# A change to a kernel

A Trainium2 kernel in raw Bass. Each change is traced through the code before it is run; then its result is given, and at the end why.

## The inputs

From the reference program:

~~~python
kernel_name = 'mk_xattn_ffn_d2_seqx_r8_d7d098'
~~~

The reference program's inputs, by name, type and shape:

~~~text
x: float32 [8, 128, 512]
ctx_4096: float32 [8, 128, 512]
mask_1x1xSxS2_ff0: float32 [1, 1, 128, 128]
mask_BxSxS2_bk0: bool [8, 128, 128]
L0_xattn_Wq: float32 [4096, 512]
L0_xattn_Wk: float32 [1024, 512]
L0_xattn_Wv: float32 [1024, 512]
L0_xattn_Wo: float32 [512, 4096]
L0_xattn_q_norm_w: float32 [128]
L0_xattn_k_norm_w: float32 [128]
L0_ffn_A_w: float32 [512, 512]
L0_ffn_B_w: float32 [512, 512]
L0_ffn_Wq_w: float32 [16, 512]
L0_ffn_keys: float32 [64, 16]
L1_xattn_position_bias: float32 [32, 128, 128]
L1_xattn_ln_weight: float32 [512]
L1_xattn_w_q: float32 [4096, 512]
L1_xattn_w_k: float32 [4096, 512]
L1_xattn_w_v: float32 [4096, 512]
L1_xattn_w_out: float32 [512, 4096]
L1_ffn_w1: int32 [5504, 64]
L1_ffn_s1: float32 [11008]
L1_ffn_w2: int32 [5504, 64]
L1_ffn_s2: float32 [11008]
L1_ffn_w3: int32 [5504, 64]
L1_ffn_s3: float32 [11008]
~~~

## The kernel

This version passes the check below. Parts that the changes do not touch are left out, as marked.

~~~python
from contextlib import ExitStack
import concourse.bass as bass
from concourse import mybir
F32 = mybir.dt.float32
F32R = mybir.dt.float32r
I32 = mybir.dt.int32
U8 = mybir.dt.uint8
ALU = mybir.AluOpType
ACT = mybir.ActivationFunctionType
AX = mybir.AxisListType
P = 128
D = 512
KT = D // P
NB = 8
TOK = NB * P
HALF = TOK // 2
H = 32
KVH = 8
GH = H // KVH
GROUPS = H // GH
NE, RANK, RD = 64, 8, 16
HID = 1376
HT = -(-HID // P)
# ... lines 24 to 27 left out
class Chunks:
    def __init__(self, before, pattern, times=1):
# ... lines 30 to 41 left out
    def low(self, t, i):
# ... lines 43 to 50 left out
):
# ... lines 52 to 60 left out
    with ExitStack() as top:
# ... lines 62 to 139 left out
        with ExitStack() as s:
            pk = alloc(s, "pk", [P, 3, D], I32)
            ps = alloc(s, "ps", [P, 3, D])
            sh = alloc(s, "sh", [P, 3, D], I32)
            dq = alloc(s, "dq", [P, 3, D])
            w_g = alloc(s, "w_g", [P, 2, 2, D], F32R)
            w_u = alloc(s, "w_u", [P, 2, 2, D], F32R)
            w_d = alloc(s, "w_d", [P, 2, 2, D], F32R)
            h_t = alloc(s, "h_t", [P, 2, 2, TOK], F32R)
            sl = alloc(s, "sl", [P, 2, HALF])
            hf = alloc(s, "hf", [P, 2, HALF])
        bank = top.enter_context(nc.psum_tensor("bank", [P, 8, 512], F32))
# ... lines 152 to 157 left out
        ln_sems = [{n: sem(f"ln{i}_{n}") for n in ("stats", "aggr", "eps", "rstd", "nmr", "xn", "tr", "high", "low")} for i in range(4)]
# ... lines 159 to 175 left out
        pk_loaded = [sem(f"packed_loaded{i}") for i in range(3)]
        unpacked, scaled, f1_high, f1_low, ab_mm, silu_done, h_done, h_high, h_low, f1_mm, f1_added = (
            sem("f1_" + n) for n in ("unpacked", "scaled", "high", "low", "ab_mm", "silu", "h", "h_high", "h_low", "mm", "added"))
        stored = sem("stored")
        block = top.enter_context(nc.Block())
        def wait_low(eng, chunks, t, i):
            kind, n = chunks.low(t, i)
            eng.wait_ge(w_low_p if kind == "P" else w_low_d, n)
        def wait_lows(eng, chunks, t, first, last):
            for kind in "PD":
                own = [i for i in range(first, last + 1) if chunks.pattern[i] == kind]
                if own:
                    wait_low(eng, chunks, t, own[-1])
        def load(sp, chunks, t, i, src):
            r = i - RAW
            if isinstance(t, int) and chunks.c0 + t * chunks.n + r < 0:
                pass
            elif r >= 0:
                wait_low(sp, chunks, t, r)
            else:
                before, tb, ib = owner(chunks, t, r)
                wait_low(sp, before, tb, ib)
            sp.dma_start(raw[:, chunks.slot(i), :], src).then_inc(raw_loaded[chunks.slot(i)], 16)
        order = [kv_c, q0_c, l0_c, l0e_c, f0_c, l1_c, l1e_c]
        def owner(chunks, t, r):
            if not isinstance(t, int) or t > 0:
# ... lines 202 to 208 left out
            at = b.n * b.times + r
            return b, at // b.n, at % b.n
        def high(act, chunks, t, i, dst):
            act.wait_ge(raw_loaded[chunks.slot(i)], chunks.loaded(t, i))
            act.activation(dst, raw[:, chunks.slot(i), :], ACT.Copy).then_inc(w_high, 1)
        def low(eng, chunks, t, i, dst, dst_high):
            eng.wait_ge(w_high, chunks.high(t, i))
            eng.tensor_tensor(dst, raw[:, chunks.slot(i), :], dst_high.bitcast(F32), ALU.subtract).then_inc(
                w_low_p if chunks.pattern[i] == "P" else w_low_d, 1)
        def product(pe, dst, terms, first=True, final=True, before=None):
            n = len(terms)
            for k, ((lh, ll), (rh, rl)) in enumerate(terms):
                if before:
                    before(k)
                pe.matmul(dst, lh, rh, start=(first and k == 0), stop=False)
                pe.matmul(dst, lh, rl, start=False, stop=False)
                last = pe.matmul(dst, ll, rh, start=False, stop=(final and k == n - 1))
            return last
        def xn_tile(b):
            return [(xn_t[:, 0, kt, b * P:(b + 1) * P], xn_t[:, 1, kt, b * P:(b + 1) * P]) for kt in range(KT)]
        def xn_half(f):
            return [(xn_t[:, 0, kt, f * HALF:(f + 1) * HALF], xn_t[:, 1, kt, f * HALF:(f + 1) * HALF]) for kt in range(KT)]
        def ctx_tile(b):
            return [(wide[:, 0, kt, b * P:(b + 1) * P], wide[:, 1, kt, b * P:(b + 1) * P]) for kt in range(KT)]
# ... lines 233 to 238 left out
        def transposes(pe, dst, src):
            for k in range(4):
                last = pe.transpose(bank[:, dst, k * P:(k + 1) * P], src[:, k * P:(k + 1) * P], ident[:, :])
            return last
        LN_BANKS = ((4, 5), (6, 7), (2, 3), (2, 3))
        def ln_stats(dve, i, b):
            L = ln_sems[i]
# ... lines 246 to 251 left out
        def ln_rstd(pool, i, f):
            L = ln_sems[i]
            pool.wait_ge(L["eps"], f + 1)
            pool.tensor_tensor(rs[:, 4 * f:4 * f + 4], ve[:, 4 * f:4 * f + 4], minus_half[:, 0:4], ALU.pow).then_inc(L["rstd"], 1)
        def ln_nmr(dve, i, f):
            L = ln_sems[i]
            dve.wait_ge(L["rstd"], f + 1)
            dve.scalar_tensor_tensor(nmr[:, 4 * f:4 * f + 4], mv[:, 4 * f:4 * f + 4, 0], -1.0, rs[:, 4 * f:4 * f + 4],
                                     ALU.mult, ALU.mult).then_inc(L["nmr"], 1)
        def ln_apply(act, i, b):
            L = ln_sems[i]
            act.wait_ge(L["nmr"], b // 4 + 1)
            if b >= 2:
                act.wait_ge(L["tr"], b - 1)
            act.activation(xn[:, b % 2, :], x[:, b, :], ACT.Identity, bias=nmr[:, b:b + 1], scale=rs[:, b:b + 1]).then_inc(L["xn"], 1)
        def ln_transpose(pe, i, b, src=None, ready=None):
            L = ln_sems[i]
            pe.wait_ge(ready or L["xn"], b + 1)
            if b >= 2:
                pe.wait_ge(L["low"], b - 1)
            transposes(pe, LN_BANKS[i][b % 2], (src or xn)[:, b % 2, :]).then_inc(L["tr"], 1)
        def ln_high(act, i, b):
            L = ln_sems[i]
            act.wait_ge(L["tr"], b + 1)
            act.activation(xn_t[:, 0, :, b * P:(b + 1) * P], heads4(bank[:, LN_BANKS[i][b % 2], :]), ACT.Copy).then_inc(L["high"], 1)
        def ln_low(dve, i, b):
            L = ln_sems[i]
            dve.wait_ge(L["high"], b + 1)
            dve.tensor_tensor(xn_t[:, 1, :, b * P:(b + 1) * P], heads4(bank[:, LN_BANKS[i][b % 2], :]),
                              xn_t[:, 0, :, b * P:(b + 1) * P].bitcast(F32), ALU.subtract).then_inc(L["low"], 1)
        def kv_slot(m, part, kt):
            return (w_o0 if m % 2 == 0 else kv_w1)[:, part, kt, :]
# ... lines 284 to 287 left out
        def kv_dst(i, part):
            what, m, kt = kv_what(i)
            return wide[:, part, kt, m * HALF:(m + 1) * HALF] if what == "ctx" else kv_slot(m, part, kt)
        def kv_src(i):
            what, m, kt = kv_what(i)
            return ctx_t[m, kt] if what == "ctx" else (l0_k if m < 2 else l0_v)[m % 2, kt]
        def kv_free(eng, i):
            if i == 16:
                eng.wait_ge(kv_mm, 8)
            if i == 20:
                eng.wait_ge(kv_mm, 16)
        def wq_slot(par, part, kt):
            if isinstance(par, int):
                return wide[:, part, kt, par * D:(par + 1) * D]
            return wide[:, part, kt, bass.ds(par * D, D)]
        L0_ITEMS = [("q", 0, 0), ("o", 0, 1), ("o", 1, 1), ("o", 2, 2), ("o", 3, 2), ("q", 1, 3), ("q", 2, 4), ("q", 3, 5)]
        def l0_items(g, b, last):
            if last:
                return [(l0e_c, 0, k, "o", k) for k, bb in enumerate((1, 1, 2, 2)) if bb == b]
            return [(l0_c, g, k, what, piece) for k, (what, piece, bb) in enumerate(L0_ITEMS) if bb == b]
        def l0_dst(g, what, piece, part):
            return w_o0[:, part, piece, :] if what == "o" else wq_slot((g + 1) % 2, part, piece)
        def l0_free(eng, g, b, what, piece):
            first = isinstance(g, int) and g == 0
            if what == "o" and piece == 0:
                if first:
                    eng.wait_ge(kv_mm, 32)
                else:
                    eng.wait_ge(o_mm, 8 * g)
        def f0_dst(i, part):
# ... lines 318 to 325 left out
            if F0_X <= i < F0_Q:
                return wide[:, part, i - F0_X, 0:HALF]
            if F0_Y <= i < F0_Q1:
                return wide[:, part, i - F0_Y, HALF:TOK]
# ... lines 330 to 345 left out
        def f0_free(eng, i):
            if i == F0_A:
                eng.wait_ge(q_mm, 56)
            if i == F0_B:
                eng.wait_ge(q_mm, 64)
            if i == F0_K:
                eng.wait_ge(o_mm, 64)
            if i == F0_X:
                eng.wait_ge(z_mm, NB)
            if i == F0_Y:
                eng.wait_ge(f0_mm, NB)
        F0_EARLY = {3: (F0_R, F0_A), 4: (F0_A + 1, F0_A + 2), 5: (F0_A + 3,), 6: (F0_B, F0_B + 1), 7: (F0_B + 2, F0_B + 3)}
        def l1_items(g, j, last):
            if last:
                return [(l1e_c, 0, L1E[(j, w)], w) for w in "oqk" if (j, w) in L1E]
            return [(l1_c, g, 4 * j + k, w) for k, w in enumerate("oqkv")]
# ... lines 362 to 369 left out
        def l1_src(g, j, what):
            n = 4 * g + j
            if what == "v":
                return l1_v[bass.ds(g + 1, 1), j].rearrange("a p n -> (a p) n")
            w, k = {"q": (l1_q, n + 2), "k": (l1_k, n + 2), "o": (l1_o, n)}[what]
            return w[k] if isinstance(k, int) else w[bass.ds(k, 1)].rearrange("a p n -> (a p) n")
        def l1_free(eng, g, j, what):
            if what == "q":
                eng.wait_ge(k1_mm, 8 * g + 2 * j + 2)
            if what == "o" and not (isinstance(g, int) and g == 0 and j < 2):
                eng.wait_ge(o1_mm, 16 * g + 8 * (j // 2))
            if what == "v" and j == 0:
                eng.wait_ge(v1_mm, 8 * g + 8)
        def groups(eng, body):
            body(0, True, False)
# ... lines 385 to 390 stand in the diff
                load(sp, kv_c, 0, i, kv_src(i))
                if i == 11:
                    for b in range(NB):
                        sp.dma_start(x[:, b, :], x_in[b]).then_inc(x_loaded, 16)
            for i in range(4):
                load(sp, q0_c, 0, i, l0_q[0, i])
            def group(g, first, last):
                for b in range(NB):
                    for chunks, t, i, what, piece in l0_items(g, b, last):
                        if what == "o":
                            h = GH * g + piece
                            src = l0_o[h] if isinstance(h, int) else l0_o[bass.ds(h, 1)].rearrange("a p n -> (a p) n")
                        else:
                            src = l0_q[g + 1, piece] if isinstance(g, int) else l0_q[bass.ds(g + 1, 1), piece].rearrange("a p n -> (a p) n")
                        load(sp, chunks, t, i, src)
            groups(sp, group)
            for i in range(f0_c.n):
                load(sp, f0_c, 0, i, f0_src(i))
                if i == F0_K:
                    sp.wait_ge(o_mm, 64)
                    sp.dma_start(lnw[:, :], ln_w.partition_broadcast(P)).then_inc(lnw_loaded, 16)
            sp.wait_ge(ln_sems[2]["tr"], NB)
            for h in range(2):
                sp.dma_start(b_sb[:, h, :], bias[h]).then_inc(bias_loaded[h], 16)
            def group1(g, first, last):
                for j in range(GH):
                    for chunks, t, i, what in l1_items(g, j, last):
                        load(sp, chunks, t, i, l1_src(g, j, what))
                    if not (last and j >= 2):
                        n = 4 * g + j
                        src = bias[n + 2] if isinstance(n, int) else bias[bass.ds(n + 2, 1)].rearrange("a p n -> (a p) n")
                        sp.wait_ge(s1_biased, 2 * n + 2)
                        sp.dma_start(b_sb[:, j % 2, :], src).then_inc(bias_loaded[j % 2], 16)
# ... lines 424 to 435 stand in the diff
            sp.wait_ge(stored, 16 * NB)
        @block.gpsimd
        def _(pool):
            pool.memset(minus_half[:, :], -0.5).then_inc(ones_set, 1)
            pool.memset(ident[:, :], 0.0).then_inc(ident_set, 1)
            pool.wait_ge(ident_set, 1)
            pool.affine_select(out=ident[:, :], in_=ident[:, :], compare_op=ALU.not_equal, fill=1.0, base=0,
                               pattern=[[-1, P]], channel_multiplier=1).then_inc(ident_set, 1)
            pool.wait_ge(ones_set, 1)
            at = {0: range(0, 12), 1: range(12, 16), 9: range(16, 20), 17: range(20, 24)}
            for i in range(24):
                for c in at.get(i, ()):
                    if kv_c.pattern[c] == "P":
                        low(pool, kv_c, 0, c, kv_dst(c, 1), kv_dst(c, 0))
# ... lines 450 to 457 left out
            for c in range(4):
                if q0_c.pattern[c] == "P":
                    low(pool, q0_c, 0, c, wq_slot(0, 1, c), wq_slot(0, 0, c))
            def square(s, b):
                pool.wait_ge(q_out, s + 1)
                if not (isinstance(s, int) and s == 0):
                    pool.wait_ge(q_sum, s)
                pool.tensor_tensor(q_sq[:, :], q_raw[:, b % 2, :], q_raw[:, b % 2, :], ALU.mult).then_inc(q_squared, 1)
            def normalise(s, b):
                pool.wait_ge(q_eps, s + 1)
                if not (isinstance(s, int) and s == 0):
# ... lines 469 to 476 left out
            def group(g, first, last):
                for b in range(NB):
# ... lines 479 to 483 left out
                    for chunks, t, i, what, piece in l0_items(g, b, last):
                        if chunks.pattern[i] == "P":
                            low(pool, chunks, t, i, l0_dst(g, what, piece, 1), l0_dst(g, what, piece, 0))
                    if last:
                        for i in F0_EARLY.get(b, ()):
                            low(pool, f0_c, 0, i, f0_dst(i, 1), f0_dst(i, 0))
# ... lines 490 to 492 left out
            def low0(first, last):
                for i in range(first, last):
                    low(pool, f0_c, 0, i, f0_dst(i, 1), f0_dst(i, 0))
# ... lines 496 to 500 left out
            def residual(f):
                for b in range(4 * f, 4 * f + 4):
                    pool.wait_ge(ln_sems[2]["xn"], b + 1)
# ... lines 504 to 506 left out
            rms(0)
            ln_rstd(pool, 2, 1)
            residual(0)
            rms(1)
            low0(F0_Y, F0_Q1)
            residual(1)
            low0(F0_Q1, F0_N)
            def group1(g, first, last):
                for j in range(GH):
# ... lines 516 to 532 stand in the diff
                             (shr[:, :], shift_r), (keys[:, :], f0_keys)):
                act.dma_start(dst, src).then_inc(small_loaded, 16)
            def kv_high(i):
                kv_free(act, i)
                high(act, kv_c, 0, i, kv_dst(i, 0))
            for i in range(12):
                kv_high(i)
            ahead = {1: range(12, 16), 9: range(16, 20), 17: range(20, 24)}
            for i in range(32):
# ... lines 542 to 545 left out
                if m < 2:
                    if i >= 4:
                        act.wait_ge(kt_mm, i - 3)
                    act.activation(k_raw[:, i % 4, :], bank[:, i % 2, :], ACT.Copy)
# ... lines 550 to 552 left out
                else:
                    act.activation(v0[:, b, (m - 2) * D:(m - 1) * D], bank[:, i % 2, :], ACT.Copy).then_inc(kv_out, 1)
                if 20 <= i < 20 + NB:
                    ln_apply(act, 0, i - 20)
                if 22 <= i < 22 + NB:
                    ln_high(act, 0, i - 22)
# ... lines 559 to 562 left out
            def q_evac(s, b):
                act.wait_ge(q_mm, s + 1)
                if not (isinstance(s, int) and s < 2):
                    act.wait_ge(qt_mm, s - 1)
                act.activation(q_raw[:, b % 2, :], bank[:, 0, :], ACT.Copy).then_inc(q_out, 1)
            q_evac(0, 0)
            q_evac(1, 1)
            def pt_evac(s):
                act.wait_ge(pt_mm, s + 1)
                if not (isinstance(s, int) and s == 0):
                    act.wait_ge(pv_mm, s)
                act.activation(p_t0[:, :], bank[:, 3, :], ACT.Copy).then_inc(pt_out, 1)
            def ot_evac(s, b):
                act.wait_ge(pv_mm, s + 1)
                if not (isinstance(s, int) and s < 2):
                    act.wait_ge(o_mm, s - 1)
                act.activation(o_t0[:, b % 2, 0, :], bank[:, 5, :], ACT.Copy).then_inc(ot_high, 1)
# ... lines 580 to 586 left out
            def group(g, first, last):
                for b in range(NB):
                    s = NB * g + b
                    head = first and b == 0
# ... lines 591 to 607 left out
                    if last:
                        for i in F0_EARLY.get(b, ()):
                            high0(i)
                        if b == 7:
                            ln_apply(act, 1, 0)
                            ln_apply(act, 1, 1)
            groups(act, group)
            s = NB * GROUPS
            ln_high(act, 1, 0)
            ln_high(act, 1, 1)
            pt_evac(s - 1)
            ln_apply(act, 1, 2)
            ln_apply(act, 1, 3)
            ln_high(act, 1, 2)
            ln_high(act, 1, 3)
            ot_evac(s - 1, 1)
            def r_evac(f):
                act.wait_ge(r_mm, f + 1)
                act.activation(qr[:, f * HALF:(f + 1) * HALF], bank[0:RD, 3, :], ACT.Copy).then_inc(r_out, 1)
            def z_evac(b):
                act.wait_ge(z_mm, b + 1)
                act.activation(z[:, b, :], bank[:, b % 2, :], ACT.Copy).then_inc(z_out, 1)
            ln_apply(act, 1, 4)
            ln_apply(act, 1, 5)
# ... lines 632 to 634 left out
            for b in (4, 5):
                ln_high(act, 1, b)
                ln_apply(act, 1, b + 2)
                z_evac(b - 2)
            ln_high(act, 1, 6)
            ln_high(act, 1, 7)
# ... lines 641 to 648 left out
            for b in range(NB):
# ... lines 650 to 652 left out
                act.activation(z_t[:, b % 2, 0, :], bank[:, 4 + b % 2, :], ACT.Copy).then_inc(zt_high, 1)
                if b == 0:
                    high0(F0_Q)
            def squares(f):
                act.wait_ge(ln_sems[2]["nmr"], f + 1)
                for b in range(4 * f, 4 * f + 4):
                    if b >= 1:
                        act.wait_ge(ln2_ss, b)
                    act.activation(rep1[:, :, :].rearrange("p b e -> p (b e)"), x[:, b, :], ACT.Square, bias=nmr[:, b:b + 1],
                                   scale=rs[:, b:b + 1], accum_out=hs[:, b:b + 1]).then_inc(ln2_ss, 1)
            def apply2(b):
# ... lines 664 to 666 left out
                ln_apply(act, 2, b)
            def qk_evac(n, j, k):
                act.wait_ge(q1_mm if k < 2 else k1_mm, 2 * n + k % 2 + 1)
                dst = (q_t1 if k < 2 else k_t1)[:, j % 2, (k % 2) * HALF:(k % 2 + 1) * HALF]
                act.activation(dst, bank[:, k % 2, :], ACT.Copy).then_inc(q1_out if k < 2 else k1_out, 1)
            def v_evac(g, b):
                act.wait_ge(v1_mm, 8 * g + b + 1)
                act.activation(v1[:, b, :], bank[:, 6 + b % 2, :], ACT.Copy).then_inc(v1_out, 1)
# ... lines 675 to 678 left out
            for b in range(4):
                v_evac(0, b)
                ln_high(act, 2, b)
# ... lines 682 to 689 left out
            for b in range(4, NB):
                v_evac(0, b)
                ln_high(act, 2, b)
# ... lines 693 to 698 left out
            def group1(g, first, last):
                for j in range(GH):
                    n = 4 * g + j
                    head0 = first and j == 0
                    end = last and j == GH - 1
# ... lines 704 to 709 left out
                    for f in range(2):
# ... lines 711 to 717 left out
                        if not end:
# ... lines 719 to 721 left out
                    for f in range(2):
# ... lines 723 to 725 left out
                        act.activation(p_t1[:, f, :], bank[:, 4, :], ACT.Copy).then_inc(pt1_out, 1)
                        if not end:
                            qk_evac(n + 1, j + 1, 2 + f)
                        act.wait_ge(pv1_mm, 2 * n + f + 1)
                        if not (first and j < 2):
                            act.wait_ge(o1_mm, 16 * g + 8 * (j // 2))
                        act.activation(o_t1[:, j % 2, 0, f * HALF:(f + 1) * HALF], bank[:, 5, :], ACT.Copy).then_inc(ot1_high, 1)
                        if f == 0:
                            item(1)
                    item(2)
                    item(3)
                    if j == GH - 1 and not last:
# ... lines 738 to 787 stand in the diff
                if chunks.pattern[i] == "D":
                    low(dve, chunks, t, i, dst(1), dst(0))
            for i in range(12):
                lows(kv_c, 0, i, lambda q: kv_dst(i, q))
            dve.wait_ge(small_loaded, 16 * 7)
            dve.scalar_tensor_tensor(qk_w[:, :], qn_w[:, :], float(P) ** 0.5, kn_w[:, :], ALU.mult, ALU.mult).then_inc(qk_w_set, 1)
            dve.wait_ge(qk_w_set, 1)
            for i in range(20):
                if i < 16:
# ... lines 797 to 809 left out
                if 3 <= i < 19:
# ... lines 811 to 813 left out
                    dst = k_t[:, :].rearrange("p (g t) -> p g t", g=KVH)[:, 4 * m:4 * m + 4, b * P:(b + 1) * P]
                    dve.tensor_scalar(dst, heads4(bank[:, 2, :]), qk_w[:, 0:1], None, ALU.mult).then_inc(kt_out, 1)
# ... lines 816 to 818 left out
            ln_nmr(dve, 0, 0)
            ln_nmr(dve, 0, 1)
# ... lines 821 to 824 left out
            def q_sums(s):
                dve.wait_ge(q_squared, s + 1)
                if not (isinstance(s, int) and s == 0):
# ... lines 828 to 830 left out
                if not (isinstance(s, int) and s == 0):
                    dve.wait_ge(q_rstd, s)
                dve.tensor_scalar(sc0[:, 3, :], sc0[:, 7, :], EPS * P, None, ALU.add).then_inc(q_eps, 1)
            def qt_evac(s):
                dve.wait_ge(qt_mm, s + 1)
                if not (isinstance(s, int) and s == 0):
# ... lines 837 to 844 left out
            def ot_lo(s, b):
                dve.wait_ge(ot_high, s + 1)
                dve.tensor_tensor(o_t0[:, b % 2, 1, :], bank[:, 5, :], o_t0[:, b % 2, 0, :].bitcast(F32), ALU.subtract).then_inc(ot_low, 1)
            def w_lows(g, b, last):
                for chunks, t, i, what, piece in l0_items(g, b, last):
                    if chunks.pattern[i] == "D":
                        low(dve, chunks, t, i, l0_dst(g, what, piece, 1), l0_dst(g, what, piece, 0))
            def group(g, first, last):
                for b in range(NB):
                    s = NB * g + b
                    head = first and b == 0
# ... lines 856 to 861 left out
                    if not (first and b < 2):
                        dve.wait_ge(pv_mm, s - 1)
                    src = v0[:, b, g * P:(g + 1) * P] if isinstance(g, int) else v0[:, b, bass.ds(g * P, P)]
                    dve.tensor_copy(v_st[:, b % 2, :], src).then_inc(v_staged, 1)
                    if b == 2:
                        w_lows(g, b, last)
                    if not (first and b < 3):
                        if not (first and b == 3):
# ... lines 870 to 888 left out
                    if last and b == 6:
                        ln_nmr(dve, 1, 0)
# ... lines 891 to 904 left out
            ln_nmr(dve, 1, 1)
# ... lines 906 to 915 left out
            dve.tensor_tensor(gate[:, :, :], scr[:, :, :], top1[:, :, 0:1].broadcast_to([P, NB, NE]), ALU.subtract).then_inc(sub_done, 1)
# ... lines 917 to 940 left out
            for b in range(NB):
# ... lines 942 to 944 left out
                dve.tensor_tensor(z_t[:, b % 2, 1, :], bank[:, 4 + b % 2, :], z_t[:, b % 2, 0, :].bitcast(F32), ALU.subtract).then_inc(zt_low, 1)
# ... lines 946 to 949 left out
                if b == 5:
                    ln_nmr(dve, 2, 0)
# ... lines 952 to 954 left out
            def weighted(b):
                dve.wait_ge(ln_sems[2]["xn"], b + 1)
                dve.wait_ge(ln2_rr, b // 4 + 1)
                if b >= 2:
                    dve.wait_ge(ln_sems[2]["tr"], b - 1)
# ... lines 960 to 964 left out
            ln_nmr(dve, 2, 1)
            for b in range(4):
                ln_low(dve, 2, b)
                if b < 2:
                    weighted(b + 2)
            rms(1)
            weighted(4)
            weighted(5)
            for b in range(4, NB):
# ... lines 974 to 983 stand in the diff
                else:
                    for c in range(4):
                        a = sh[:, k, :].rearrange("p (a c) -> p a c", c=4)[:, :, c]
# ... lines 987 to 996 stand in the diff
            dve.tensor_scalar(m1[:, :, :], m1u[:, :, :], -1.0, -MASKED, ALU.add, ALU.mult).then_inc(mask_set, 1)
            dve.wait_ge(mask_set, 1)
            def group1(g, first, last):
                for j in range(GH):
                    n = 4 * g + j
                    head0 = first and j == 0
                    par = j % 2
                    for f in range(2):
                        k = 2 * n + f
                        dve.wait_ge(s1_mm, k + 1)
                        if f == 0:
                            dve.wait_ge(bias_loaded[par], 16 * ((GH // 2) * g + j // 2 + 1))
                        if not head0:
                            dve.wait_ge(p1_exp, k - 1)
                        dve.tensor_tensor(sm1[:, f], bank[:, 2 + f, :].rearrange("p (b n) -> p b n", b=4), repeat(b_sb[:, par, :], 4),
# ... lines 1012 to 1015 left out
                        dve.tensor_reduce(nmx1[:, f], sm1[:, f], AX.X, ALU.max, negate=True).then_inc(s1_max, 1)
                        dve.wait_ge(s1_max, k + 1)
                        dve.tensor_scalar(nmx1[:, f], nmx1[:, f], -MAX_FLOOR, None, ALU.min).then_inc(s1_floor, 1)
                    for f in range(2):
                        k = 2 * n + f
                        dve.wait_ge(p1_exp, k + 1)
                        dve.tensor_scalar(inv1[:, f], sum1[:, f], 1e-30, None, ALU.max).then_inc(p1_guard, 1)
                        dve.wait_ge(p1_guard, k + 1)
                        dve.reciprocal(inv1[:, f], inv1[:, f]).then_inc(p1_inv, 1)
# ... lines 1025 to 1038 stand in the diff
                        if not (first and j == 1):
                            dve.wait_ge(x1_added, u - 7)
                        elif b == 0:
                            dve.wait_ge(ln2_res, NB)
                        dve.tensor_tensor(x[:, b, :], bank[:, 6 + b % 2, :], x[:, b, :], ALU.add).then_inc(x1_added, 1)
                        if last and j == 3:
                            dve.wait_ge(x1_added, u + 1)
                            ln_stats(dve, 3, b)
# ... lines 1047 to 1084 stand in the diff
            for i in range(32):
                m, b = i // 8, i % 8
                before = None
                if i == 0:
                    before = lambda kt: wait_lows(pe, kv_c, 0, 2 * kt, 2 * kt + 1)
                elif i == 4:
                    before = lambda kt: wait_lows(pe, kv_c, 0, 8 + kt, 8 + kt)
                elif b == 0:
                    before = lambda kt: wait_lows(pe, kv_c, 0, 8 + 4 * m + kt, 8 + 4 * m + kt)
                if i >= 2:
                    pe.wait_ge(kv_out, i - 1)
                product(pe, bank[:, i % 2, :], [(l, (kv_slot(m, 0, kt), kv_slot(m, 1, kt))) for kt, l in enumerate(ctx_tile(b))],
# ... lines 1097 to 1105 left out
            def q_mms(s, b, par, before):
                if not (isinstance(s, int) and s == 0):
                    pe.wait_ge(q_out, s)
                product(pe, bank[:, 0, :], [(l, (wq_slot(par, 0, kt), wq_slot(par, 1, kt))) for kt, l in enumerate(xn_tile(b % NB))],
                        before=before).then_inc(q_mm, 1)
            def q_transposes(s, b):
                pe.wait_ge(q_hat, s + 1)
                if not (isinstance(s, int) and s == 0):
                    pe.wait_ge(qt_out, s)
                transposes(pe, 2, q_raw[:, b % 2, :]).then_inc(qt_mm, 1)
            pe.wait_ge(ln_sems[0]["low"], NB)
            pe.wait_ge(kt_out, 16)
            q_mms(0, 0, 0, lambda kt: wait_lows(pe, q0_c, 0, kt, kt))
            q_mms(1, 1, 0, None)
            q_transposes(0, 0)
            def pt(s):
                pe.wait_ge(p_norm, s + 1)
                if not (isinstance(s, int) and s == 0):
                    pe.wait_ge(pt_out, s)
                transposes(pe, 3, p0[:, :, :].rearrange("p h n -> p (h n)")).then_inc(pt_mm, 1)
            def pv(s, b):
                pe.wait_ge(pt_out, s + 1)
                pe.wait_ge(v_staged, s + 1)
                if not (isinstance(s, int) and s == 0):
                    pe.wait_ge(ot_low, s)
                pe.matmul(bank[:, 5, :], v_st[:, b % 2, :], p_t0[:, :], start=True, stop=True).then_inc(pv_mm, 1)
            def project(s, b, before=None):
                pe.wait_ge(ot_low, s + 1)
                if not (isinstance(s, int) and s == 0):
                    pe.wait_ge(x_added, s)
                product(pe, bank[:, 1, :], [((o_t0[:, b % 2, 0, h * P:(h + 1) * P], o_t0[:, b % 2, 1, h * P:(h + 1) * P]),
                                             (w_o0[:, 0, h, :], w_o0[:, 1, h, :])) for h in range(GH)], before=before).then_inc(o_mm, 1)
            def group(g, first, last):
                for b in range(NB):
                    s = NB * g + b
                    head = first and b == 0
# ... lines 1142 to 1144 left out
                    at = g * TOK + b * P
                    rhs = k_t[:, at:at + P] if isinstance(at, int) else k_t[:, bass.ds(at, P)]
# ... lines 1147 to 1151 left out
                    if not (last and b >= 6):
                        if b < 6:
                            q_mms(s + 2, b + 2, g % 2, None)
                        else:
                            need = (lambda kt: wait_lows(pe, l0_c, g, 4 + kt if kt else 0, 4 + kt if kt else 0)) if b == 6 else None
# ... lines 1157 to 1161 left out
                    if not (first and b < 2):
# ... lines 1163 to 1178 left out
            def router(f):
                pe.wait_ge(ln_sems[1]["low"], 4 * f + 4)
# ... lines 1181 to 1184 left out
                terms = [((w_r[:, 0, kt * P:(kt + 1) * P], w_r[:, 1, kt * P:(kt + 1) * P]), r) for kt, r in enumerate(xn_half(f))]
                product(pe, bank[:, 3, :], terms).then_inc(r_mm, 1)
            def experts(b):
# ... lines 1188 to 1193 left out
                product(pe, bank[:, b % 2, :], [(l, (wide[:, 0, kt, 0:D], wide[:, 1, kt, 0:D])) for kt, l in enumerate(xn_tile(b))]).then_inc(z_mm, 1)
# ... lines 1195 to 1219 left out
            for b in range(NB):
# ... lines 1221 to 1223 left out
                terms = [((z_t[:, b % 2, 0, kt * P:(kt + 1) * P], z_t[:, b % 2, 1, kt * P:(kt + 1) * P]),
                          (wide[:, 0, kt, D:2 * D], wide[:, 1, kt, D:2 * D])) for kt in range(KT)]
                product(pe, bank[:, 6 + b % 2, :], terms).then_inc(f0_mm, 1)
                if b + 2 < NB:
                    zt(b + 2)
            def qk(n, j, k, pieces=range(KT)):
                w = (w_q1 if k < 2 else w_k1)[:, j % 2]
                f = k % 2
                if pieces[0] == 0 and not (isinstance(n, int) and n == 0):
# ... lines 1233 to 1236 left out
                tokens = xn_half(f) if k < 2 else [
                    (wide[:, 0, kt, f * HALF:(f + 1) * HALF], wide[:, 1, kt, f * HALF:(f + 1) * HALF]) for kt in range(KT)]
                mm = product(pe, bank[:, f, :], [((w[:, 0, kt * P:(kt + 1) * P], w[:, 1, kt * P:(kt + 1) * P]), tokens[kt]) for kt in pieces],
                             first=pieces[0] == 0, final=pieces[-1] == KT - 1)
                if pieces[-1] == KT - 1:
                    mm.then_inc(q1_mm if k < 2 else k1_mm, 1)
            def values(g, b, first):
                if first:
# ... lines 1245 to 1250 left out
                product(pe, bank[:, 6 + b % 2, :], [(l, (w_v1[:, 0, kt, :], w_v1[:, 1, kt, :])) for kt, l in enumerate(ctx_tile(b))]
# ... lines 1252 to 1263 left out
            pe.wait_ge(ln_sems[2]["low"], 4)
            pe.wait_ge(k1_out, 1)
            qk(0, 0, 0)
            pe.wait_ge(ln_sems[2]["low"], NB)
            pe.wait_ge(k1_out, 2)
            qk(0, 0, 1)
            def group1(g, first, last):
                for j in range(GH):
                    n = 4 * g + j
                    head0 = first and j == 0
                    end = last and j == GH - 1
                    for f in range(2):
# ... lines 1276 to 1279 left out
                        elif f == 0:
                            pe.wait_ge(ln_sems[2]["low"], NB)
                        for b in range(4):
                            at = (4 * f + b) * P
                            mm = pe.matmul(bank[:, 2 + f, b * P:(b + 1) * P], q_t1[:, j % 2, at:at + P], k_t1[:, j % 2, at:at + P],
                                           start=True, stop=True)
                        mm.then_inc(s1_mm, 1)
                    if not end:
                        if first and j == 0:
# ... lines 1289 to 1298 left out
                    for f in range(2):
# ... lines 1300 to 1303 left out
                        if not end:
# ... lines 1305 to 1322 left out
                    for b in range(NB if j % 2 else 0):
                        pe.wait_ge(ot1_low, 2 * n + b // 4 + 1)
                        u = 16 * g + 8 * (j // 2) + b
                        if not (first and j == 1 and b < 2):
                            pe.wait_ge(x1_added, u - 1)
                        if j == 1 and b < 2:
                            pe.wait_ge(v1_out, 8 * g + 8)
                        terms = [((o_t1[:, h, 0, b * P:(b + 1) * P], o_t1[:, h, 1, b * P:(b + 1) * P]), (w_o1[:, h, 0, :], w_o1[:, h, 1, :]))
                                 for h in range(2)]
                        product(pe, bank[:, 6 + b % 2, :], terms).then_inc(o1_mm, 1)
                    if j == GH - 1 and not last:
                        wait_lows(pe, l1_c, g, 15, 15)
                        for b in range(NB):
                            values(g + 1, b, False)
# ... lines 1337 to 1368 stand in the diff
    from concourse.bass_utils import run_bass_kernel_spmd
    a = {k: np.asarray(v) for k, v in inputs.items()}
    def columns(w):
        return w.reshape(-1, D, KT, P).transpose(0, 2, 3, 1)
    def heads(w):
        return w.reshape(-1, P, KT, P).transpose(0, 3, 2, 1).reshape(-1, P, D)
    def outs(w):
        return w.reshape(D, -1, P).transpose(1, 2, 0)
    def filled(w, rows):
# ... lines 1378 to 1382 left out
    hidden = HT * P
    gate_up = {}
    for n in ("1", "3"):
        gate_up["p" + n] = heads(filled(both(a["L1_ffn_w" + n]).reshape(HID, D), hidden))
        gate_up["s" + n] = heads(filled(np.repeat(a["L1_ffn_s" + n], 64).reshape(HID, D), hidden))
    down_p = filled(both(a["L1_ffn_w2"]).reshape(D, HID).T, hidden).reshape(HT, P, D)
    down_s = filled(np.repeat(a["L1_ffn_s2"], 64).reshape(D, HID).T, hidden).reshape(HT, P, D)
    lower = (np.arange(P)[:, None] + HID * np.arange(4)[None, :]) % P >= 64
    arrays = {
# ... lines 1392 to 1394 left out
        "ctx_t": a["ctx_4096"].reshape(2, HALF, KT, P).transpose(0, 2, 3, 1),
# ... lines 1396 to 1403 left out
        "f1_p1": gate_up["p1"], "f1_s1": gate_up["s1"], "f1_p3": gate_up["p3"], "f1_s3": gate_up["s3"],
# ... lines 1405 to 1416 left out
~~~

## The check

Each version is built for the chip and then run in the instruction-level simulator with its race detector on. The run must end, and the outputs must be finite and agree with the reference within bounds. A version can fail by a data race, a semaphore race, a deadlock, NaN or inf, wrong values, a read of memory that it has not written, or a refusal by the build. The simulator fills memory that was never written with NaN and refuses most reads of bytes that still belong to an earlier tile.

## Change 1, to the kernel above

~~~diff
--- before.py
+++ after.py
@@ -385,6 +385,14 @@
             with eng.Fori(1, GROUPS - 1) as g:
                 body(g, False, False)
             body(GROUPS - 1, False, True)
+        def tiles(eng, body):
+            for t in range(3):
+                body(t, t % 2)
+            with eng.Fori(1, (HT - 3) // 2) as i:
+                body(i * 2 + 1, 1)
+                body(i * 2 + 2, 0)
+            for t in range(HT - 2, HT + 1):
+                body(t, t % 2)
         @block.sync
         def _(sp):
             for i in range(kv_c.n):
@@ -424,12 +432,16 @@
             groups(sp, group1)
             sp.wait_ge(k1_mm, 2 * H)
             sp.wait_ge(v1_mm, NB * GROUPS)
-            for t in range(HT):
+            def packed(t, first=False):
                 for k, (p, s_) in enumerate(((f1_p1, f1_s1), (f1_p3, f1_s3), (f1_p2, f1_s2))):
-                    if t >= 1:
+                    if not first:
                         sp.wait_ge(scaled, 3 * (t - 1) + k + 1)
-                    sp.dma_start(pk[:, k, :], p[t]).then_inc(pk_loaded[k], 16)
-                    sp.dma_start(ps[:, k, :], s_[t]).then_inc(pk_loaded[k], 16)
+                    for dst, src in ((pk, p), (ps, s_)):
+                        at = src[t] if isinstance(t, int) else src[bass.ds(t, 1)].rearrange("a p n -> (a p) n")
+                        sp.dma_start(dst[:, k, :], at).then_inc(pk_loaded[k], 16)
+            packed(0, True)
+            with sp.Fori(1, HT) as t:
+                packed(t)
             for b in range(NB):
                 sp.wait_ge(f1_added, NB * (HT - 1) + b + 1)
                 sp.dma_start(out[b], x[:, b, :]).then_inc(stored, 16)
@@ -516,17 +528,18 @@
                     for chunks, t, i, what in l1_items(g, j, last):
                         low(pool, chunks, t, i, l1_dst(j, what, 1), l1_dst(j, what, 0))
             groups(pool, group1)
-            def low1(t, k, dst):
+            def low1(t, par, k, dst):
                 pool.wait_ge(f1_high, 3 * t + k + 1)
-                pool.tensor_tensor(dst[:, t % 2, 1, :], dq[:, k, :], dst[:, t % 2, 0, :].bitcast(F32), ALU.subtract).then_inc(f1_low, 1)
-            low1(0, 0, w_g)
+                pool.tensor_tensor(dst[:, par, 1, :], dq[:, k, :], dst[:, par, 0, :].bitcast(F32), ALU.subtract).then_inc(f1_low, 1)
+            low1(0, 0, 0, w_g)
             ln_rstd(pool, 3, 0)
-            low1(0, 1, w_u)
-            low1(0, 2, w_d)
             ln_rstd(pool, 3, 1)
-            for t in range(1, HT):
+            low1(0, 0, 1, w_u)
+            low1(0, 0, 2, w_d)
+            def tile(t, par):
                 for k, w in enumerate((w_g, w_u, w_d)):
-                    low1(t, k, w)
+                    low1(t + 1, 1 - par, k, w)
+            tiles(pool, tile)
         @block.scalar
         def _(act):
             for dst, src in ((m0[:, :], mask0), (qn_w[:, :], q_norm), (kn_w[:, :], k_norm), (m1u[:, :, :], mask1), (shl[:, :], shift_l),
@@ -738,50 +751,57 @@
                         for b in range(NB):
                             v_evac(g + 1, b)
             groups(act, group1)
-            def high1(t, k, dst):
+            def high1(t, par, k, dst, reused=True):
                 act.wait_ge(scaled, 3 * t + k + 1)
-                if t >= 2:
+                if reused:
                     if k < 2:
-                        act.wait_ge(ab_mm, 4 * (t - 1))
+                        act.wait_ge(ab_mm, 4 * t - 4)
                     else:
-                        act.wait_ge(f1_mm, NB * (t - 1))
-                act.activation(dst[:, t % 2, 0, :], dq[:, k, :], ACT.Copy).then_inc(f1_high, 1)
-            def silu(t, f):
+                        act.wait_ge(f1_mm, NB * t - NB)
+                act.activation(dst[:, par, 0, :], dq[:, k, :], ACT.Copy).then_inc(f1_high, 1)
+            def silu(t, f, first):
                 act.wait_ge(ab_mm, 4 * t + 2 * f + 2)
-                if t >= 1:
-                    act.wait_ge(h_done, 2 * (t - 1) + f + 1)
+                if not first:
+                    act.wait_ge(h_done, 2 * t + f - 1)
                 act.activation(sl[:, f, :], bank[:, 2 * f, :], ACT.Silu).then_inc(silu_done, 1)
-            def h_split(t, f):
+            def h_split(t, par, f, reused):
                 act.wait_ge(h_done, 2 * t + f + 1)
-                if t >= 2:
-                    act.wait_ge(f1_mm, NB * (t - 1))
-                act.activation(h_t[:, t % 2, 0, f * HALF:(f + 1) * HALF], hf[:, f, :], ACT.Copy).then_inc(h_high, 1)
-            high1(0, 0, w_g)
+                if reused:
+                    act.wait_ge(f1_mm, NB * t - NB)
+                act.activation(h_t[:, par, 0, f * HALF:(f + 1) * HALF], hf[:, f, :], ACT.Copy).then_inc(h_high, 1)
+            high1(0, 0, 0, w_g, False)
             ln_apply(act, 3, 0)
             ln_apply(act, 3, 1)
             ln_high(act, 3, 0)
             ln_apply(act, 3, 2)
             ln_high(act, 3, 1)
             ln_apply(act, 3, 3)
+            ln_high(act, 3, 2)
+            ln_high(act, 3, 3)
             act.wait_ge(o1_mm, 4 * H)
-            high1(0, 1, w_u)
-            high1(0, 2, w_d)
-            for b in range(4, NB):
+            high1(0, 0, 1, w_u, False)
+            high1(0, 0, 2, w_d, False)
+            ln_apply(act, 3, 4)
+            ln_apply(act, 3, 5)
+            for b in range(6, NB):
                 ln_high(act, 3, b - 2)
                 ln_apply(act, 3, b)
             ln_high(act, 3, 6)
             ln_high(act, 3, 7)
-            high1(1, 0, w_g)
-            high1(1, 1, w_u)
-            for t in range(HT):
-                for f in range(2):
-                    silu(t, f)
-                    h_split(t, f)
-                if t + 1 < HT:
-                    high1(t + 1, 2, w_d)
-                if t + 2 < HT:
-                    high1(t + 2, 0, w_g)
-                    high1(t + 2, 1, w_u)
+            high1(1, 1, 0, w_g, False)
+            high1(1, 1, 1, w_u, False)
+            def tile(t, par):
+                first = isinstance(t, int) and t == 0
+                end = t if isinstance(t, int) else 0
+                for f in range(2 if end < HT else 0):
+                    silu(t, f, first)
+                    h_split(t, par, f, not (isinstance(t, int) and t < 2) )
+                    if f == 0 and end + 1 < HT:
+                        high1(t + 1, 1 - par, 2, w_d, not first)
+                if end + 2 < HT:
+                    high1(t + 2, par, 0, w_g)
+                    high1(t + 2, par, 1, w_u)
+            tiles(act, tile)
         @block.vector
         def _(dve):
             def lows(chunks, t, i, dst):
@@ -974,10 +994,10 @@
                 ln_low(dve, 2, b)
                 if b < 6:
                     weighted(b + 2)
-            def unpack(t, k):
+            def unpack(t, k, first=False):
                 dve.wait_ge(pk_loaded[k], 32 * (t + 1))
-                if t >= 1:
-                    dve.wait_ge(scaled, 3 * (t - 1) + k + 1)
+                if not first:
+                    dve.wait_ge(scaled, 3 * t + k - 2)
                 if k < 2:
                     dve.tensor_scalar(sh[:, k, :], pk[:, k, :], shl[:, 0:1], shr[:, 0:1], ALU.logical_shift_left,
                                       ALU.arith_shift_right).then_inc(unpacked, 1)
@@ -987,10 +1007,10 @@
                         i = pk[:, k, :].rearrange("p (a c) -> p a c", c=4)[:, :, c]
                         u = dve.tensor_scalar(a, i, shl[:, c:c + 1], shr[:, c:c + 1], ALU.logical_shift_left, ALU.arith_shift_right)
                     u.then_inc(unpacked, 1)
-            def scale(t, k):
+            def scale(t, k, first=False):
                 u = 3 * t + k
                 dve.wait_ge(unpacked, u + 1)
-                if t >= 1:
+                if not first:
                     dve.wait_ge(f1_low, u - 2)
                 dve.tensor_tensor(dq[:, k, :], sh[:, k, :], ps[:, k, :], ALU.mult).then_inc(scaled, 1)
             dve.wait_ge(zt_mm, NB)
@@ -1025,14 +1045,12 @@
                         dve.wait_ge(p1_inv, k + 1)
                         dve.tensor_tensor(p1[:, f], p1[:, f], over(inv1[:, f], P), ALU.mult).then_inc(p1_norm, 1)
                     for f in range(2):
+                        if last and j == 3:
+                            for k in range(3):
+                                (scale if f else unpack)(0, k, True)
                         dve.wait_ge(ot1_high, 2 * n + f + 1)
                         dve.tensor_tensor(o_t1[:, par, 1, f * HALF:(f + 1) * HALF], bank[:, 5, :],
                                           o_t1[:, par, 0, f * HALF:(f + 1) * HALF].bitcast(F32), ALU.subtract).then_inc(ot1_low, 1)
-                    if last and j == 3:
-                        for k in range(3):
-                            unpack(0, k)
-                        for k in range(3):
-                            scale(0, k)
                     for b in range(NB if j % 2 else 0):
                         u = 16 * g + 8 * (j // 2) + b
                         dve.wait_ge(o1_mm, u + 1)
@@ -1047,38 +1065,37 @@
                             if b == 5:
                                 ln_nmr(dve, 3, 0)
             groups(dve, group1)
-            ln_nmr(dve, 3, 1)
-            for b in range(2):
+            for b in range(4):
                 ln_low(dve, 3, b)
+                if b == 0:
+                    ln_nmr(dve, 3, 1)
             for k in range(3):
                 unpack(1, k)
-            for b in range(2, NB):
+            for b in range(4, NB):
                 ln_low(dve, 3, b)
             for k in range(3):
                 scale(1, k)
-            for t in range(HT + 1):
-                if t < HT:
-                    for f in range(2):
+            def tile(t, par):
+                first = isinstance(t, int) and t == 0
+                end = t if isinstance(t, int) else 1
+                for f in range(2):
+                    if end < HT:
                         dve.wait_ge(silu_done, 2 * t + f + 1)
-                        if t >= 1:
-                            dve.wait_ge(h_low, 2 * (t - 1) + f + 1)
+                        if not first:
+                            dve.wait_ge(h_low, 2 * t + f - 1)
                         dve.tensor_tensor(hf[:, f, :], bank[:, 2 * f + 1, :], sl[:, f, :], ALU.mult).then_inc(h_done, 1)
                         dve.wait_ge(h_high, 2 * t + f + 1)
-                        dve.tensor_tensor(h_t[:, t % 2, 1, f * HALF:(f + 1) * HALF], hf[:, f, :],
-                                          h_t[:, t % 2, 0, f * HALF:(f + 1) * HALF].bitcast(F32), ALU.subtract).then_inc(h_low, 1)
-                if t + 2 < HT:
-                    for k in range(3):
-                        unpack(t + 2, k)
-                if t >= 1:
-                    for b in range(NB):
-                        u = NB * (t - 1) + b
-                        dve.wait_ge(f1_mm, u + 1)
-                        if t >= 2:
-                            dve.wait_ge(f1_added, u - NB + 1)
+                        dve.tensor_tensor(h_t[:, par, 1, f * HALF:(f + 1) * HALF], hf[:, f, :],
+                                          h_t[:, par, 0, f * HALF:(f + 1) * HALF].bitcast(F32), ALU.subtract).then_inc(h_low, 1)
+                    for b in range(4 * f, 4 * f + 4) if not first else ():
+                        dve.wait_ge(f1_mm, NB * t - NB + b + 1)
+                        if not (isinstance(t, int) and t == 1):
+                            dve.wait_ge(f1_added, NB * t - 2 * NB + b + 1)
                         dve.tensor_tensor(x[:, b, :], bank[:, 4 + b % 4, :], x[:, b, :], ALU.add).then_inc(f1_added, 1)
-                if t + 2 < HT:
-                    for k in range(3):
-                        scale(t + 2, k)
+                    if end + 2 < HT:
+                        for k in range(3):
+                            (scale if f else unpack)(t + 2, k)
+            tiles(dve, tile)
         @block.tensor
         def _(pe):
             pe.wait_ge(ident_set, 2)
@@ -1337,32 +1354,37 @@
             groups(pe, group1)
             for b in range(4):
                 ln_transpose(pe, 3, b)
-            def gate_up(t):
-                pe.wait_ge(f1_low, 3 * t + 2)
+            def gate_up(t, par, f):
+                first = isinstance(t, int) and t == 0
+                if f == 0:
+                    pe.wait_ge(f1_low, 3 * t + 2)
+                if first:
+                    pe.wait_ge(ln_sems[3]["low"], 4 * f + 4)
+                for k, w in enumerate((w_g, w_u)):
+                    if not first:
+                        pe.wait_ge(h_done, 2 * t + f - 1)
+                    terms = [((w[:, par, 0, kt * P:(kt + 1) * P], w[:, par, 1, kt * P:(kt + 1) * P]), r) for kt, r in enumerate(xn_half(f))]
+                    product(pe, bank[:, 2 * f + k, :], terms).then_inc(ab_mm, 1)
+            def down(t, par, b, reused=True):
+                if reused:
+                    pe.wait_ge(f1_added, NB * t + b - 3)
+                pe.wait_ge(h_low, 2 * t + b // 4 + 1)
+                product(pe, bank[:, 4 + b % 4, :], [((h_t[:, par, 0, b * P:(b + 1) * P], h_t[:, par, 1, b * P:(b + 1) * P]),
+                                                     (w_d[:, par, 0, :], w_d[:, par, 1, :]))]).then_inc(f1_mm, 1)
+            def tile(t, par):
+                first = isinstance(t, int) and t == 0
+                end = t if isinstance(t, int) else 1
                 for f in range(2):
-                    if t == 0 and f == 0:
-                        pe.wait_ge(ln_sems[3]["low"], 4)
-                    if t == 0 and f == 1:
+                    if first and f == 1:
                         for b in range(4, NB):
                             ln_transpose(pe, 3, b)
-                        pe.wait_ge(ln_sems[3]["low"], NB)
-                    for k, w in enumerate((w_g, w_u)):
-                        if t >= 1:
-                            pe.wait_ge(h_done, 2 * (t - 1) + f + 1)
-                        terms = [((w[:, t % 2, 0, kt * P:(kt + 1) * P], w[:, t % 2, 1, kt * P:(kt + 1) * P]), r) for kt, r in enumerate(xn_half(f))]
-                        product(pe, bank[:, 2 * f + k, :], terms).then_inc(ab_mm, 1)
-            gate_up(0)
-            for t in range(HT):
-                if t + 1 < HT:
-                    gate_up(t + 1)
-                pe.wait_ge(f1_low, 3 * t + 3)
-                for b in range(NB):
-                    u = NB * t + b
-                    pe.wait_ge(h_low, 2 * t + b // 4 + 1)
-                    if u >= 4:
-                        pe.wait_ge(f1_added, u - 3)
-                    product(pe, bank[:, 4 + b % 4, :], [((h_t[:, t % 2, 0, b * P:(b + 1) * P], h_t[:, t % 2, 1, b * P:(b + 1) * P]),
-                                                         (w_d[:, t % 2, 0, :], w_d[:, t % 2, 1, :]))]).then_inc(f1_mm, 1)
+                    if end < HT:
+                        gate_up(t, par, f)
+                    if f == 0 and not first:
+                        pe.wait_ge(f1_low, 3 * t)
+                    for b in range(4 * f, 4 * f + 4) if not first else ():
+                        down(t - 1, 1 - par, b, not (isinstance(t, int) and t == 1 and f == 0))
+            tiles(pe, tile)
 def kernel(**inputs):
     import numpy as np
     import concourse.bacc as bacc
~~~

### Trace

1. The diff, hunk by hunk.
- `tiles`: new driver, three static trips, a `Fori`, three static trips; passes `t` and `par`.
- Sync: `packed` loads `pk`, `ps` in `Fori(1, HT)`; `scaled`, `pk_loaded`.
- GpSimd: `low1` takes `par`; `ln_rstd(pool, 3, 1)` moves ahead of the `w_u`, `w_d` lows; the loop becomes `low1(t + 1, 1 - par, k, w)`; `f1_high`, `f1_low`.
- Scalar: `ln_high` 2 and 3 move earlier; the `w_d` high moves between `f = 0` and `f = 1`; banks 0, 2, 3; `scaled`, `ab_mm`, `f1_mm`, `h_done`.
- Vector `unpack`, `scale`: `first` flag; `sh`, `dq`.
- Vector `group1`: `unpack(0)` moves ahead of both `ot1_low` subtractions, `scale(0)` ahead of the second.
- Vector tail: `ln_low` and `ln_nmr` reordered; adds from banks 4 to 7 split by `f`; `f1_added`.
- Tensor: `gate_up` per half, `down(t - 1)` interleaved; `f1_low`, `h_low`, `f1_added`.

2. Trips of `tiles`. `HT = -(-1376 // 128) = 11`. Static trips are t = 0, 1, 2. `Fori(1, 4)` gives i = 1, 2, 3, so t = 3, 4, 5, 6, 7, 8, with `par` 1 for `i * 2 + 1` and 0 for `i * 2 + 2`, equal to `t % 2`. `range(9, 12)` gives 9, 10, 11. Every body therefore runs twelve times, t = 0 to 11, while weight tiles exist for 0 to 10 only. Each body needs its own guard at the end.

3. Sync. `packed(0, True)`, then t = 1 to 10. At t = 1, k = 0 it waits `scaled >= 1`; at t = 10, k = 2, `scaled >= 30`. Two DMAs of 16 give the `32 * (t + 1)` that `unpack` waits for. Can the next pair fill an earlier count? It is issued only after `scaled` for the same k, which follows that wait, so no. The `bass.ds(t, 1)` form matches `l1_src`, and index 10 is the last one read.

4. Moved `unpack(0)` and `scale(0)`. `unpack` waits `pk_loaded[k] >= 32`, and the loads wait `k1_mm >= 64` and `v1_mm >= 64`; the lines that increment `k1_mm` in the last group are partly left out. `scale(0, k, True)` waits `unpacked >= k + 1`, so `sh` is written before it is read. What `sh` and `dq` share their bytes with is left out.

5. Layer norm 3. Does the new order close a cycle? Scalar `ln_high(act, 3, 2)` waits `tr >= 3`; transpose 2 waits `low >= 1`; `ln_low(dve, 3, 0)` now precedes `ln_nmr(dve, 3, 1)` and needs only `high >= 1`. `ln_nmr(dve, 3, 1)` waits `rstd >= 2`; GpSimd issues `ln_rstd(pool, 3, 1)` behind `low1(0, 0, 0, w_g)`, whose `f1_high >= 1` is the first Scalar instruction after `group1`. Then `ln_low` 1 gives `low = 2`, transpose 3 gives `tr = 4`, and `ln_high` 3 runs. `ln_apply` 4 and 5 wait `nmr >= 2` and `tr >= 3, 4`, which protect `xn[:, b % 2]`. `act.wait_ge(o1_mm, 4 * H)` still stands ahead of the `w_u` and `w_d` highs. No cycle forms here.

6. Tensor, t = 0. `gate_up(0, 0, 0)` waits `f1_low >= 2` and `low >= 4`, writes banks 0 and 1. Transposes 4 to 7 use banks 2 and 3. `gate_up(0, 0, 1)` overwrites those banks behind `pe.wait_ge(ln_sems[3]["low"], 4 * f + 4)`, which is 8; each `low` follows its `high`, so both readers have finished.

7. Middle trip, t = 5, `par` = 1. Tensor: `gate_up` waits `f1_low >= 17` and `h_done >= 9`, the Vector read of bank 1 at t = 4, which follows the Silu read of bank 0. `f1_low >= 15` covers `w_d` of tile 4, slot 0. `down(4, 0, b)` waits `f1_added >= 29 + b`; the previous user of bank `4 + b % 4` is add number 28 + b counted from 0, which matches. It also waits `h_low >= 9` or 10.
Scalar: after `h_split(5, 1, 0)`, `high1(6, 0, 2, w_d)` waits `scaled >= 21` and `f1_mm >= 40`. Can that block `silu(5, 1)` in a cycle? `scaled = 21` comes from Vector trip 4. `f1_mm = 40` needs `down(4, 0, 4..7)`, which wait `f1_added >= 33..36` from Vector trip 5, `f = 0`, and `gate_up(5, 1, 1)`, which waits `h_done >= 10` from trip 4. None needs `silu(5, 1)`.
Vector: `scale(7, 2)` waits `f1_low >= 21`, the low of that `w_d`, so `dq[:, 2]` is free. `high1(7, 1, 0, w_g)` waits `ab_mm >= 24`, all of `gate_up(5)`. The adds wait `f1_mm >= 33 + b` and `f1_added >= 25 + b`. The trip completes with every reuse ordered.

8. First down. At t = 1, `f = 0`, `down` skips `f1_added`; it waits `h_low >= 1`, which lies behind layer norm 3, whose statistics wait `x1_added` for the reads of banks 6 and 7. At `f = 1` it waits `f1_added >= 1..4`, supplied by Vector trip 1, `f = 0`.

9. Count of `f1_high`. Before the loop: three for tile 0 and two for tile 1, five in all. In `tile`, the `w_d` high runs when `end + 1 < HT`, t = 0 to 9, ten increments. The `w_g` and `w_u` highs run when `end + 2 < HT`, t = 0 to 8, eighteen increments. The total is 33, in the order `3 * t + k + 1` that `low1` expects.

10. GpSimd, last trips. The body is `low1(t + 1, 1 - par, k, w)` with no condition on `t`. Trip 0 waits `f1_high >= 4, 5, 6`. Trip 9 handles tile 10 and waits 31, 32, 33, which the Scalar stream meets. Trip 10 calls `low1(11, 1, 0, w_g)`, whose first line is `pool.wait_ge(f1_high, 3 * t + k + 1)` with value 34. Does anything raise `f1_high` past 33? `high1` is the only printed incrementer, and step 9 ends at 33, one per `scaled`, which also ends at 33 because `scale(t + 2, k)` stops at t = 8. The old loop was `range(1, HT)` and ended at tile 10. GpSimd stays at this wait for ever.

11. The other engines' last trips. Scalar at t = 11 has `range(0)` and no highs. Tensor at t = 11 skips `gate_up`, waits `f1_low >= 33`, met by GpSimd trip 9, and runs `down(10, 0, b)` up to `f1_mm = 88`. Vector adds up to `f1_added = 88`. Sync waits 81 to 88, stores, and meets `stored >= 128`. These four finish; no new engine and memory pairing appears, as GpSimd touches only `dq` and the weight slots in SBUF.

12. Weighing. Steps 3 to 8 find each printed reuse ordered by a wait, and the open points of step 4, the `k1_mm` increments and the bytes under `sh` and `dq`, rest on lines left out. The wait in step 10 is unmet on every schedule, and the subtraction behind it never executes, so no stray write to `w_g` follows. The forecast is a hang of GpSimd at `f1_high >= 34` after the other engines have ended.

Verdict before the run: it deadlocks (chance of passing: 2 in 100).

### Result

The version deadlocked.

~~~text
DeadlockException: Deadlock detected!
simulate(): machine quiescent with 11 timeline(s) still parked — deadlock:
  The program has branches, so an instruction said to be still to come may never run.
  Core 0: PL is stuck at I-1246 (TensorTensor, kernel.py:533): f1_high (Sem240) is 33 and must be >= 34. Everything found on this core that adds to it has run; ACT I-3015 (Activation, kernel.py:761) is the last in program order.
  Core 0: SP is stuck at I-10560 (EventSemaphore, just after kernel.py:447): barrier_Pool_Activation_PE_DVE_SP_release (Sem97) is 0 and must be >= 1. PL I-10563 (EventSemaphore) would add 4, but comes 9 instructions after I-1246, where PL is stuck.
  Core 0: PE is stuck at I-10556 (EventSemaphore, just after kernel.py:225): barrier_Pool_Activation_PE_DVE_SP_release (Sem97) is 0 and must be >= 1. PL I-10563 (EventSemaphore) would add 4, but comes 9 instructions after I-1246, where PL 
~~~

## Trying a fix

Step 10 found this fault: `f1_high (Sem240) is 33 and must be >= 34` is `low1(11, 1, 0, w_g)` in static trip 10. The repair must end the GpSimd lows at tile 10, as `range(1, HT)` did; an extra increment would only admit a nonexistent tile.

~~~diff
--- before.py
+++ after.py
@@ -538,5 +538,6 @@
             low1(0, 0, 2, w_d)
             def tile(t, par):
-                for k, w in enumerate((w_g, w_u, w_d)):
+                end = t if isinstance(t, int) else 0
+                for k, w in enumerate((w_g, w_u, w_d) if end + 1 < HT else ()):
                     low1(t + 1, 1 - par, k, w)
             tiles(pool, tile)
~~~

Trips 0 to 9 now issue the lows of tiles 1 to 10, with the last wait at `f1_high >= 33`, and trips 10 and 11 issue nothing. The total of `f1_low` is 33, which the Tensor wait in trip 11 needs. Looped trips keep all three lows. The remaining risk is a fault the hang hid, such as wrong values, or the left-out sharing of bytes by `sh` and `dq`; the printed waits make that unlikely. Chance of passing: 90 in 100.

The patched version passed the check.

The run confirms that ending the GpSimd lows at tile 10 lets the version pass, and no second fault showed; the patched version was not run on a chip. The patch cures the fault: trips 10 and 11 issue no low, and neither an overlap nor a part of the change is given up. Ending the last `range` of `tiles` earlier for GpSimd would serve too. The moved `unpack(0)` and `scale(0)` calls were not tested alone.

## Why change 1 failed

The rule comes from the code: every value waited for must be reached by the increments that exist. Before the change, `for t in range(1, HT)` ended the same `low1` wait at the last weight tile, so it never outran `high1`. A chip would hang too (not run): the count is fixed by the code, and the Trainium skill's "Debugging Trainium Hangs" names unsatisfiable semaphore waits as a cause of hangs.

The trace in hindsight. Step 10 decided it, from the count in step 9. One phrase of step 11 is false: "These four finish". Their printed instructions can run out, but the message shows SP at I-10560 and PE at I-10556 parked on the closing barrier, Sem97 at 0 and needing 1, so step 12's "have ended" overstates too. Step 4 rested on left-out lines, the `k1_mm` increments and the bytes under `sh` and `dq`. The patched version keeps those moved calls unchanged and passes, so the simulator raises no objection to them; that settles nothing about the chip.

To carry over. When one loop driver replaces per-engine loops and runs past the last tile, run each engine's body at the final trips and compare its largest wait value with the total increments of that semaphore. A body that works on `t + 1` or `t + 2` must stop before the tiles run out, by its own end guard or by an earlier end of its loop.
